# A change to a kernel

A Trainium2 kernel in Tile for eight cores. Each change is traced through the code before it is run; then its result is given, and at the end why.

## The inputs

From the reference program:

~~~python
kernel_name = 'mk_perceiver_d1_seqx_r4_88d1f6'
~~~

The reference program's inputs, by name, type and shape, before any split over the cores:

~~~text
x: bfloat16 [64, 64, 256]
ctx_1024: bfloat16 [64, 256, 256]
L0_xattn_Wq: bfloat16 [256, 1024]
L0_xattn_Wkv: bfloat16 [256, 2048]
L0_xattn_Wo: bfloat16 [1024, 256]
L0_xattn_bo: bfloat16 [256]
L0_attn_Wq: bfloat16 [256, 256]
L0_attn_Wk: bfloat16 [256, 256]
L0_attn_Wv: bfloat16 [256, 256]
L0_attn_ln_gamma: bfloat16 [256]
L0_attn_ln_beta: bfloat16 [256]
L0_ffn_w1: bfloat16 [1024, 256]
L0_ffn_conv_w: bfloat16 [1024, 1, 3]
L0_ffn_conv_b: bfloat16 [1024]
L0_ffn_w2: bfloat16 [256, 1024]
~~~

## The kernel

This version passes the check below.

~~~python
from concourse import bass, mybir
F32 = mybir.dt.float32
BF = mybir.dt.bfloat16
I32 = mybir.dt.int32
ALU = mybir.AluOpType
ACTF = mybir.ActivationFunctionType
AX = mybir.AxisListType
MAGIC = 12582912.0
def input_shard_spec():
    s = ("core_a", "core_b", "hbm")
    return {"x": (s, None, None), "ctx_1024": (s, None, None)}
class Kern:
    def __init__(self, tc, ins, outs):
        self.tc, self.nc, self.ins, self.outs = tc, tc.nc, ins, outs
    def load_weights(self):
        nc, ins, w = self.nc, self.ins, self.wp
        t = {}
        def tp(nm, shape, src):
            t[nm] = w.tile(shape, BF, name=nm)
            nc.sync.dma_start_transpose(t[nm][:], src)
        def mat(nm, shape, src, pat):
            t[nm] = w.tile(shape, BF, name=nm)
            nc.sync.dma_start(t[nm][:], src.rearrange(pat, p=128))
        def row(nm, key):
            t[nm] = w.tile([128, 256], BF, name=nm)
            nc.gpsimd.dma_start(t[nm][:], ins[key][:].rearrange("(o n) -> o n", o=1).broadcast_to((128, 256)))
        wkv = ins["L0_xattn_Wkv"][:, :]
        cv = ins["ctx_1024"][:, :, :].rearrange("b t d -> (b t) d")
        self.x4 = w.tile([128, 4, 256], BF, name="x4")
        nc.sync.dma_start(self.x4[:], ins["x"][:, :, :].rearrange("(i b) t d -> (b t) i d", i=4))
        tp("cx0", [128, 2, 512], cv[0:512, :])
        mat("wq", [128, 2, 1024], ins["L0_xattn_Wq"][:, :], "(c p) n -> p c n")
        tp("wkT", [128, 8, 256], wkv[:, 0:1024])
        mat("wv", [128, 2, 1024], wkv[:, 1024:2048], "(c p) n -> p c n")
        tp("cx1", [128, 2, 512], cv[512:1024, :])
        mat("wo", [128, 8, 256], ins["L0_xattn_Wo"][:, :], "(j p) n -> p j n")
        row("bo", "L0_xattn_bo")
        for k in ("Wq", "Wk", "Wv"):
            tp("a" + k, [128, 2, 256], ins["L0_attn_" + k][:, :])
        tp("w1", [128, 2, 1024], ins["L0_ffn_w1"][:, :])
        tp("w2", [128, 8, 256], ins["L0_ffn_w2"][:, :])
        t["cw"] = w.tile([128, 1024, 3], BF, name="cw")
        nc.sync.dma_start(t["cw"][:].rearrange("p c k -> p (c k)"),
                            ins["L0_ffn_conv_w"][:, 0, :].rearrange("(o c) k -> o (c k)", o=1).broadcast_to((128, 3072)))
        row("gam", "L0_attn_ln_gamma")
        row("bet", "L0_attn_ln_beta")
        self.cbz = w.tile([128, 1024], BF, name="cbz")
        nc.gpsimd.memset(self.cbz[:], 0.0)
        nc.gpsimd.dma_start(self.cbz[0:1, :], ins["L0_ffn_conv_b"][:].rearrange("(o n) -> o n", o=1))
        tp("cx2", [128, 2, 512], cv[1024:1536, :])
        tp("cx3", [128, 2, 512], cv[1536:2048, :])
        self.t = t
        self.wkT = t["wkT"]
        self.aT = {k: t["a" + k] for k in ("Wq", "Wk", "Wv")}
    def consts(self):
        nc, w = self.nc, self.wp
        self.idf = w.tile([128, 128], F32, name="idf")
        nc.gpsimd.memset(self.idf[:], 1.0)
        nc.gpsimd.affine_select(out=self.idf[:], in_=self.idf[:], pattern=[[-1, 128]], base=0,
                                channel_multiplier=1, compare_op=ALU.is_equal, fill=0.0)
        self.idb = w.tile([128, 128], BF, name="idb")
        nc.vector.tensor_copy(self.idb[:], self.idf[:])
        self.ones = w.tile([128, 128], F32, name="ones")
        nc.vector.memset(self.ones[:], 1.0)
        self.halfb = w.tile([128, 128], BF, name="halfb")
        nc.vector.memset(self.halfb[:], 0.5)
        self.mhalf = w.tile([128, 1], F32, name="mhalf")
        nc.vector.memset(self.mhalf[:], -0.5)
        io = w.tile([128, 64], I32, name="io")
        d0 = w.tile([128, 64], F32, name="d0")
        d1 = w.tile([128, 64], F32, name="d1")
        self.dist = w.tile([128, 64], F32, name="dist")
        for b in range(2):
            sl = slice(64 * b, 64 * b + 64)
            nc.gpsimd.iota(io[sl, :], pattern=[[1, 64]], base=0, channel_multiplier=-1)
        nc.vector.tensor_copy(d0[:], io[:])
        nc.vector.tensor_scalar(out=d1[:], in0=d0[:], scalar1=-1.0, scalar2=None, op0=ALU.mult)
        nc.vector.tensor_tensor(out=d0[:], in0=d0[:], in1=d1[:], op=ALU.max)
        nc.vector.tensor_scalar(out=self.dist[:], in0=d0[:], scalar1=1.0 / 1024.0, scalar2=None, op0=ALU.mult)
    def tern_scale(self, src, name):
        nc, w = self.nc, self.wp
        s = w.tile([128, 4], F32, name=name + "_s")
        for q in range(4 if name == "w1s" else 0):
            nc.vector.tensor_reduce(out=s[:, q:q + 1], in_=src[:, q * 512:(q + 1) * 512], axis=AX.X, op=ALU.add, apply_absolute_value=True)
        for q in range(0 if name == "w1s" else 4):
            junk = self.bg.tile([128, 512], BF, name="junk")
            nc.scalar.activation(out=junk[:], in_=src[:, q * 512:(q + 1) * 512], func=ACTF.Abs, accum_out=s[:, q:q + 1])
        ps = self.bank("n")
        for q in range(4):
            nc.tensor.matmul(ps[:, 0:1], self.ones[:], s[:, q:q + 1], start=(q == 0), stop=(q == 3))
        m = w.tile([128, 1], F32, name=name + "_m")
        nc.vector.tensor_scalar(out=m[:], in0=ps[:, 0:1], scalar1=1.0 / 262144.0, scalar2=1e-5, op0=ALU.mult, op1=ALU.max)
        hp = w.tile([128, 1], F32, name=name + "_hp")
        hn = w.tile([128, 1], F32, name=name + "_hn")
        nc.vector.tensor_scalar(out=hp[:], in0=m[:], scalar1=0.5, scalar2=None, op0=ALU.mult)
        nc.vector.tensor_scalar(out=hn[:], in0=m[:], scalar1=-0.5, scalar2=None, op0=ALU.mult)
        return m, hp, hn
    def ternary(self, src, hp, hn, out, v):
        nc = self.nc
        a = self.bg.tile([128, 2048], BF, name="tern", tag="th")
        nc.vector.tensor_scalar(out=a[:], in0=src, scalar1=hn[:], scalar2=v, op0=ALU.is_lt, op1=ALU.mult)
        nc.vector.tensor_scalar(out=out, in0=src, scalar1=hp[:], scalar2=v, op0=ALU.is_gt, op1=ALU.mult)
        nc.vector.tensor_tensor(out=out, in0=out, in1=a[:], op=ALU.subtract)
    def tr(self, out, in_):
        self.nc.tensor.transpose(out, in_, self.idb[:])
    def prep_rest(self):
        nc, w, t = self.nc, self.wp, self.t
        w1, w2 = t["w1"][:].rearrange("p c n -> p (c n)"), t["w2"][:].rearrange("p j n -> p (j n)")
        self.m1, hp, hn = self.tern_scale(w1, "w1s")
        yield
        t1 = t["w1"]
        self.ternary(w1, hp, hn, w1, 0.5)
        self.w1T = w.tile([128, 3, 2, 1024], BF, name="w1T")
        for k in (1, 0, 2):
            for c in range(2):
                for n in range(2):
                    ns = slice(n * 512, n * 512 + 512)
                    nc.gpsimd.tensor_tensor(out=self.w1T[:, k, c, ns], in0=t1[:, c, ns], in1=t["cw"][:, ns, k], op=ALU.mult)
        yield
        self.m2, hp, hn = self.tern_scale(w2, "w2s")
        yield
        self.w2T = t["w2"]
        self.ternary(w2, hp, hn, w2, 1.0)
        yield
    def rstd(self, var, tag):
        nc, s = self.nc, self.sm
        rs = s.tile([128, 1], F32, name=tag + "rs")
        ve = s.tile([128, 1], F32, name=tag + "ve")
        nc.vector.tensor_scalar(out=ve[:], in0=var, scalar1=1e-5, scalar2=None, op0=ALU.add)
        nc.gpsimd.tensor_tensor(out=rs[:], in0=ve[:], in1=self.mhalf[:], op=ALU.pow)
        return rs
    def stats(self, src, tag):
        nc, s = self.nc, self.sm
        st = s.tile([128, 6], F32, name=tag + "st")
        nc.vector.bn_stats(out=st[:], in_=src)
        ag = s.tile([128, 2], F32, name=tag + "ag")
        nc.vector.bn_aggr(out=ag[:], in_=st[:])
        return ag
    def ln(self, src, out, tag):
        nc, s = self.nc, self.sm
        st = s.tile([128, 6], F32, name=tag + "st")
        nc.vector.bn_stats(out=st[:], in_=src)
        ag = s.tile([128, 2], F32, name=tag + "ag")
        nc.vector.bn_aggr(out=ag[:], in_=st[:])
        rs = self.rstd(ag[:, 1:2], tag)
        nc.vector.tensor_scalar(out=out, in0=src, scalar1=ag[:, 0:1], scalar2=rs[:], op0=ALU.subtract, op1=ALU.mult)
    def bank(self, tag, dt=F32):
        if len(tag) > 1:
            self.nb = getattr(self, "nb", 0) + 1
            tag = tag[self.nb % len(tag)]
        return self.ps.tile([128, 512] if dt == F32 else [128, 1024], dt, name="ps" + tag, tag=tag, bufs=self.banks[tag])
    def front(self, i, d):
        nc, s, b, t = self.nc, self.sm, self.bg, self.t
        cxT = d["cxT"] = t["cx%d" % i]
        xn = self.xn[i]
        tags = ["f", "a"] if i == 0 else ["f"]
        nb = [0]
        def bank(dt=F32):
            nb[0] += 1
            return self.bank(tags[nb[0] % len(tags)], dt)
        def evac(dst, src):
            self.evn += 1
            (nc.vector.tensor_copy if self.evn % (2, 4, 16, 16)[i] == 0 else nc.scalar.copy)(dst, src)
        xnT = self.trans2(xn, "xnT", "f")
        qT = b.tile([128, 8, 128], BF, name="qT", bufs=1)
        for hh in range(2):
            ps = bank()
            for j in range(hh * 4, hh * 4 + 4):
                for c in range(2):
                    nc.tensor.matmul(ps[:, (j % 4) * 128:(j % 4 + 1) * 128], t["wq"][:, c, j * 128:(j + 1) * 128], xnT[:, c, :], start=(c == 0), stop=(c == 1))
            evac(qT[:, hh * 4:hh * 4 + 4], ps[:].rearrange("p (j n) -> p j n", j=4))
            yield
        qp = d["qp"] = b.tile([128, 2, 2, 8, 2, 64], BF, name="qp")
        for hh in range(2):
            for c in range(2):
                pp = [bank() for _ in range(2)]
                for j in range(4):
                    for par in range(2):
                        jj = hh * 4 + j
                        nc.tensor.matmul(pp[par][:, j * 128:(j + 1) * 128], self.wkT[par * 64:par * 64 + 64, jj, c * 128:(c + 1) * 128],
                                         qT[par * 64:par * 64 + 64, jj, :], start=True, stop=True)
                for par in range(2):
                    evac(qp[:, c, hh, par * 4:par * 4 + 4].rearrange("p a b q -> p (a b q)"), pp[par][:])
                yield
        d["nv"] = 0
        V = d["V"] = b.tile([128, 4, 16, 65], BF, name="V")
        nc.gpsimd.memset(V[:, :, :, 64:65], 1.0)
        for n in range(2):
            for k in range(4):
                ps = bank()
                for c in range(2):
                    nc.tensor.matmul(ps[:], cxT[:, c, k * 128:(k + 1) * 128], t["wv"][:, c, n * 512:(n + 1) * 512], start=(c == 0), stop=(c == 1))
                evac(V[:, k, n * 8:n * 8 + 8, 0:64], ps[:].rearrange("p (h d) -> p h d", h=8))
                d["nv"] = n * 4 + k + 1
                yield
    def back(self, i, d, safe=False):
        nc, s, b, t = self.nc, self.sm, self.bg, self.t
        cxT, qp, V, x = d["cxT"], d["qp"], d["V"], self.x4[:, i]
        tags, nb = ("bf" if i == 3 else "b"), [0]
        def bank(dt=F32):
            nb[0] += 1
            return self.bank(tags[nb[0] % len(tags)], dt)
        xb = b.tile([128, 256], F32, name="xb")
        nc.gpsimd.tensor_tensor(out=xb[:], in0=x, in1=t["bo"][:], op=ALU.add)
        PT = b.tile([128, 4, 2, 8, 64], BF, name="PT")
        o = b.tile([128, 16, 64], BF, name="o", bufs=1)
        for hh in range(2):
            if safe:
                self.safe_probs(hh, qp, cxT, PT)
            for k in range(0 if safe else 4):
                ps = bank()
                for c in range(2):
                    nc.tensor.matmul(ps[:], cxT[:, c, k * 128:(k + 1) * 128], qp[:, c, hh, :, k // 2, :], start=(c == 0), stop=(c == 1))
                nc.scalar.activation(out=PT[:, k, hh].rearrange("p a q -> p (a q)"), in_=ps[:], func=ACTF.Exp, scale=0.125)
                yield
            while d["nv"] < hh * 4 + 4:
                yield
            for g in range(2):
                po = bank()
                for hl in range(4):
                    h = hh * 8 + g * 4 + hl
                    for bb in range(2):
                        for kc in range(2):
                            nc.tensor.matmul(po[bb * 64:bb * 64 + 64, hl * 65:hl * 65 + 65], PT[:, bb * 2 + kc, hh, (h % 2) * 4 + (h % 8) // 2, :],
                                             V[:, bb * 2 + kc, h, :], start=(kc == 0), stop=(kc == 1))
                pv = po[:, 0:260].rearrange("p (h e) -> p h e", h=4)
                h0 = hh * 8 + g * 4
                r = self.sums[:, i, h0:h0 + 4]
                nc.vector.reciprocal(out=r, in_=pv[:, :, 64])
                nc.vector.tensor_tensor(out=o[:, h0:h0 + 4, :], in0=pv[:, :, 0:64],
                                        in1=r.rearrange("p (h o) -> p h o", o=1).broadcast_to((128, 4, 64)), op=ALU.mult)
                yield
        oT = b.tile([128, 8, 128], BF, name="oT", bufs=1)
        pp = bank(BF)
        of = o[:].rearrange("p h d -> p (h d)")
        for j in range(8):
            self.tr(pp[:, j * 128:(j + 1) * 128], of[:, j * 128:(j + 1) * 128])
        nc.vector.tensor_copy(oT[:].rearrange("p j n -> p (j n)"), pp[:])
        yield
        pw = bank()
        for j in range(8):
            nc.tensor.matmul(pw[:, 0:256], oT[:, j], t["wo"][:, j], start=(j == 0), stop=(j == 7))
        x1 = b.tile([128, 256], F32, name="x1")
        nc.vector.tensor_tensor(out=x1[:], in0=pw[:, 0:256], in1=xb[:], op=ALU.add)
        d["x1"] = x1
        yield
    def safe_probs(self, hh, qp, cxT, PT):
        nc, s, b = self.nc, self.sm, self.bg
        for g in range(4):
            ps = self.bank("f")
            for u in range(2):
                for bb in range(2):
                    for c in range(2):
                        nc.tensor.matmul(ps[bb * 64:bb * 64 + 64, u * 256:u * 256 + 256], qp[:, c, hh, g * 2 + u, bb, :],
                                         cxT[:, c, bb * 256:bb * 256 + 256], start=(c == 0), stop=(c == 1))
            mx = s.tile([128, 2], F32, name="mx")
            nc.vector.tensor_reduce(out=mx[:], in_=ps[:].rearrange("p (u k) -> p u k", u=2), axis=AX.X, op=ALU.max)
            nc.vector.tensor_scalar(out=mx[:], in0=mx[:], scalar1=-0.125, scalar2=None, op0=ALU.mult)
            P = b.tile([128, 2, 256], BF, name="P", tag="P2")
            for u in range(2):
                nc.scalar.activation(out=P[:, u], in_=ps[:, u * 256:u * 256 + 256], func=ACTF.Exp, bias=mx[:, u:u + 1], scale=0.125)
            pp = self.bank("n", BF)
            for u in range(2):
                for kc in range(2):
                    self.tr(pp[:, (u * 2 + kc) * 128:(u * 2 + kc + 1) * 128], P[:, u, kc * 128:(kc + 1) * 128])
            for u in range(2):
                for bb in range(2):
                    nc.vector.tensor_copy(PT[:, bb * 2:bb * 2 + 2, hh, g * 2 + u, :],
                                          pp[:, u * 256:u * 256 + 256].rearrange("p (k a q) -> p k a q", k=2, a=2)[:, :, bb, :])
    def trans2(self, src, name, tag):
        nc = self.nc
        o = self.bg.tile([128, 2, 128], BF, name=name)
        pp = self.bank(tag, BF)
        for c in range(2):
            self.tr(pp[:, c * 128:(c + 1) * 128], src[:, c * 128:(c + 1) * 128])
        nc.vector.tensor_copy(o[:], pp[:, 0:256].rearrange("p (c n) -> p c n", c=2))
        return o
    def attn(self, i, x1, out, safe=False):
        tag = ("a", "a", "a", "fb")[i]
        nc, s, b, t = self.nc, self.sm, self.bg, self.t
        y = b.tile([128, 256], BF, name="y")
        self.ln(x1[:], y[:], "l2")
        xb = b.tile([128, 256], F32, name="x1b", tag="xb")
        nc.gpsimd.tensor_tensor(out=xb[:], in0=x1[:], in1=t["bet"][:], op=ALU.add)
        yield
        yT = self.trans2(y, "yT", tag)
        yield
        pq = []
        for k in ("Wq", "Wk"):
            pq.append(self.bank(tag))
            for ec in range(2):
                for c in range(2):
                    nc.tensor.matmul(pq[-1][:, ec * 128:(ec + 1) * 128], self.aT[k][:, c, ec * 128:(ec + 1) * 128], yT[:, c], start=(c == 0), stop=(c == 1))
        qs, ks = (1, 0) if safe else (0, 1)
        k2 = b.tile([128, 2, 128], BF, name="k2")
        nc.vector.tensor_copy(k2[:].rearrange("p c n -> p (c n)"), pq[ks][:, 0:256])
        q2 = b.tile([128, 2, 2, 2, 64], BF, name="q2")
        for par in range(2):
            nc.scalar.activation(out=q2[:, :, :, par, :], in_=pq[qs][:, 0:256].rearrange("p (c b k) -> p c b k", c=2, b=2),
                                 func=ACTF.Copy, scale=self.pmask[:, par:par + 1])
        pv = self.bank(tag)
        for c in range(2):
            nc.tensor.matmul(pv[:, 0:256], yT[:, c], self.aT["Wv"][:, c, :], start=(c == 0), stop=(c == 1))
        v2 = b.tile([128, 16, 17], BF, name="v2")
        nc.gpsimd.memset(v2[:, :, 16:17], 1.0)
        nc.scalar.copy(v2[:, :, 0:16], pv[:, 0:256].rearrange("p (h d) -> p h d", h=16))
        yield
        S = b.tile([128, 4, 4, 64], F32, name="S", tag="th")
        for i4 in range(4):
            pb = self.bank(tag)
            for ec in range(2):
                for bb in range(2):
                    nc.tensor.matmul(pb[bb * 64:bb * 64 + 64, ec * 128:(ec + 1) * 128], k2[i4 * 32:i4 * 32 + 32, ec, bb * 64:bb * 64 + 64],
                                     q2[i4 * 32:i4 * 32 + 32, ec, bb].rearrange("p r k -> p (r k)"), start=True, stop=True,
                                     tile_position=(i4 * 32, bb * 64))
            nc.vector.tensor_tensor(out=S[:, i4], in0=pb[:, 0:256].rearrange("p (e k) -> p e k", e=4),
                                    in1=self.dist[:].rearrange("p (o k) -> p o k", o=1).broadcast_to((128, 4, 64)), op=ALU.mult)
        yield
        if safe:
            P = self.safe_self_probs(S)
        else:
            P = b.tile([128, 4, 4, 64], BF, name="P2")
        po = self.bank(tag)
        for u in range(2):
            if not safe:
                nc.scalar.activation(out=P[:, 2 * u:2 * u + 2].rearrange("p a b q -> p (a b q)"),
                                     in_=S[:, 2 * u:2 * u + 2].rearrange("p a b q -> p (a b q)"), func=ACTF.Exp)
            for i4 in (2 * u, 2 * u + 1):
                for e in range(4):
                    h = (e // 2) * 8 + i4 * 2 + e % 2
                    for bb in range(2):
                        bs = slice(bb * 64, bb * 64 + 64)
                        nc.tensor.matmul(po[bs, h * 17:(h + 1) * 17], P[bs, i4, e, :], v2[bs, h, :], start=True, stop=True,
                                         tile_position=(bb * 64, bb * 64))
        yield
        pov = po[:, 0:272].rearrange("p (h e) -> p h e", h=16)
        r = self.sums[:, i, 16:32]
        nc.vector.reciprocal(out=r, in_=pov[:, :, 16])
        ao = b.tile([128, 16, 16], F32, name="ao")
        nc.vector.tensor_tensor(out=ao[:], in0=pov[:, :, 0:16], in1=r.rearrange("p (h o) -> p h o", o=1).broadcast_to((128, 16, 16)), op=ALU.mult)
        yield
        af = ao[:].rearrange("p h d -> p (h d)")
        ag = self.stats(af, "l3")
        rs = self.rstd(ag[:, 1:2], "l3")
        nc.vector.scalar_tensor_tensor(out=af, in0=af, scalar=ag[:, 0:1], in1=t["gam"][:], op0=ALU.subtract, op1=ALU.mult)
        x2 = b.tile([128, 256], F32, name="x2")
        nc.vector.scalar_tensor_tensor(out=x2[:], in0=af, scalar=rs[:], in1=xb[:], op0=ALU.mult, op1=ALU.add)
        out.append(x2)
        yield
    def safe_self_probs(self, S):
        nc, s, b = self.nc, self.sm, self.bg
        Sf = S[:].rearrange("p a e k -> p (a e) k")
        mx = s.tile([128, 16], F32, name="mx2")
        nc.vector.tensor_reduce(out=mx[:], in_=Sf, axis=AX.X, op=ALU.max)
        nc.vector.tensor_tensor(out=Sf, in0=Sf, in1=mx[:].rearrange("p (h o) -> p h o", o=1).broadcast_to((128, 16, 64)), op=ALU.subtract)
        Pq = b.tile([128, 16, 64], BF, name="Pq", tag="P2")
        nc.scalar.activation(out=Pq[:], in_=Sf, func=ACTF.Exp)
        P = b.tile([128, 4, 4, 64], BF, name="P2")
        for half in range(2):
            pp = self.bank("n")
            for e in range(8):
                for bb in range(2):
                    bs = slice(bb * 64, bb * 64 + 64)
                    nc.tensor.matmul(pp[bs, e * 64:(e + 1) * 64], Pq[bs, half * 8 + e, :], self.idb[bs, bs], start=True, stop=True,
                                     tile_position=(bb * 64, bb * 64))
            nc.vector.tensor_copy(P[:, half * 2:half * 2 + 2].rearrange("p a e q -> p (a e q)"), pp[:])
        return P
    def bias(self, tag):
        phs = []
        for n in range(2):
            phs.append(self.bank(tag))
            self.nc.tensor.matmul(phs[n][:], self.halfb[:], self.cbz[:, n * 512:n * 512 + 512], start=True, stop=False)
        return phs
    def ffn(self, i, x2, res):
        tag = ("n", "n", "a", "fb")[i]
        nc, s, b, t = self.nc, self.sm, self.bg, self.t
        ag = self.stats(x2[:], "l4")
        rs = self.rstd(ag[:, 1:2], "l4")
        z = b.tile([128, 256], F32, name="z")
        nc.vector.tensor_scalar(out=z[:], in0=x2[:], scalar1=ag[:, 0:1], scalar2=None, op0=ALU.subtract)
        am = s.tile([128, 1], F32, name="am")
        nc.vector.tensor_reduce(out=am[:], in_=z[:], axis=AX.X, op=ALU.max, apply_absolute_value=True)
        nc.vector.tensor_scalar(out=am[:], in0=am[:], scalar1=rs[:], scalar2=1e-5, op0=ALU.mult, op1=ALU.max)
        sc = s.tile([128, 1], F32, name="sc")
        nc.vector.reciprocal(out=sc[:], in_=am[:])
        nc.vector.tensor_scalar(out=sc[:], in0=sc[:], scalar1=rs[:], scalar2=127.0, op0=ALU.mult, op1=ALU.mult)
        dq = s.tile([128, 1], F32, name="dq")
        nc.vector.tensor_scalar(out=dq[:], in0=am[:], scalar1=self.m1[:], scalar2=1.0 / 127.0, op0=ALU.mult, op1=ALU.mult)
        nc.vector.tensor_scalar(out=z[:], in0=z[:], scalar1=sc[:], scalar2=MAGIC, op0=ALU.mult, op1=ALU.add)
        zq = b.tile([128, 256], BF, name="zq")
        nc.vector.tensor_scalar(out=zq[:], in0=z[:], scalar1=MAGIC, scalar2=dq[:], op0=ALU.subtract, op1=ALU.mult)
        zT = b.tile([128, 3, 2, 2, 64], BF, name="zT")
        nc.gpsimd.memset(zT[:], 0.0)
        yield
        if i == 3:
            phs = self.bias(tag)
        pp = self.bank(tag, BF)
        for c in range(2):
            self.tr(pp[:, c * 128:(c + 1) * 128], zq[:, c * 128:(c + 1) * 128])
        pv = pp[:, 0:256].rearrange("p (c b n) -> p c b n", c=2, b=2)
        nc.vector.tensor_copy(zT[:, 1], pv)
        nc.scalar.copy(zT[:, 0, :, :, 1:64], pv[:, :, :, 0:63])
        nc.scalar.copy(zT[:, 2, :, :, 0:63], pv[:, :, :, 1:64])
        yield
        if i < 3:
            phs = self.bias(tag)
        h = b.tile([128, 1024], F32, name="h", tag="th")
        ah = s.tile([128, 2], F32, name="ah")
        for n in range(2):
            ns = slice(n * 512, n * 512 + 512)
            ph = phs[n]
            for k in (1, 0, 2):
                for c in range(2):
                    nc.tensor.matmul(ph[:], zT[:, k, c].rearrange("p b n -> p (b n)"), self.w1T[:, k, c, ns], start=False, stop=(k == 2 and c == 1))
            nc.scalar.activation(out=h[:, ns], in_=ph[:], func=ACTF.Tanh)
            nc.vector.scalar_tensor_tensor(out=h[:, ns], in0=h[:, ns], scalar=1.0, in1=ph[:], op0=ALU.add, op1=ALU.mult)
            nc.vector.tensor_reduce(out=ah[:, n:n + 1], in_=h[:, ns], axis=AX.X, op=ALU.max, apply_absolute_value=True)
            yield
        am = s.tile([128, 1], F32, name="am2")
        nc.vector.tensor_scalar(out=am[:], in0=ah[:, 0:1], scalar1=ah[:, 1:2], scalar2=1e-5, op0=ALU.max, op1=ALU.max)
        nc.vector.tensor_scalar(out=am[:], in0=am[:], scalar1=1.0 / 127.0, scalar2=None, op0=ALU.mult)
        sc = s.tile([128, 1], F32, name="sc2")
        nc.vector.reciprocal(out=sc[:], in_=am[:])
        dq = s.tile([128, 1], F32, name="dq2")
        nc.vector.tensor_tensor(out=dq[:], in0=am[:], in1=self.m2[:], op=ALU.mult)
        hq = b.tile([128, 1024], BF, name="hq")
        hT = b.tile([128, 8, 128], BF, name="hT")
        pp = self.bank(tag, BF)[:].rearrange("p (j n) -> p j n", j=8)
        for n in range(2):
            ns = slice(n * 512, n * 512 + 512)
            nc.vector.tensor_scalar(out=h[:, ns], in0=h[:, ns], scalar1=sc[:], scalar2=MAGIC, op0=ALU.mult, op1=ALU.add)
            nc.scalar.activation(out=hq[:, ns], in_=h[:, ns], func=ACTF.Copy, bias=-MAGIC)
            for j in range(4 * n, 4 * n + 4):
                self.tr(pp[:, j], hq[:, j * 128:(j + 1) * 128])
        yield
        nc.vector.tensor_copy(hT[:, 0:4], pp[:, 0:4])
        nc.scalar.copy(hT[:, 4:8], pp[:, 4:8])
        pf = self.bank(tag)
        for j in range(8):
            nc.tensor.matmul(pf[:, 0:256], hT[:, j], self.w2T[:, j], start=(j == 0), stop=(j == 7))
        nc.vector.scalar_tensor_tensor(out=res, in0=pf[:, 0:256], scalar=dq[:], in1=x2[:], op0=ALU.mult, op1=ALU.add)
    def run(self):
        tc, nc = self.tc, self.nc
        with tc.sbuf_pool(name="w", bufs=1) as self.wp, tc.sbuf_pool(name="sm", bufs=3) as self.sm, \
                tc.sbuf_pool(name="bg", bufs=2) as self.bg, tc.sbuf_pool(name="sm3", bufs=2) as self.sm3, \
                tc.sbuf_pool(name="bg3", bufs=1) as self.bg3, tc.psum_pool(name="ps", bufs=1) as self.ps:
            self.banks = {"f": 2, "b": 2, "a": 2, "n": 2}
            with tc.block(schedule_with_timeline_sim=True):
                warm = self.wp.tile([128, 512], BF, name="warm")
                nc.vector.memset(warm[:], 0.0)
                wps = self.bank("b")
                for _ in range(16):
                    nc.tensor.matmul(wps[:], warm[:, 0:128], warm[:], start=True, stop=True)
                self.load_weights()
                self.consts()
                self.pmask = self.wp.tile([128, 2], F32, name="pmask")
                for par in range(2):
                    nc.vector.tensor_reduce(out=self.pmask[:, par:par + 1],
                                            in_=self.idf[:].rearrange("p (a r d) -> p a r d", a=4, r=2)[:, :, par, :],
                                            axis=AX.XY, op=ALU.add)
                self.xn = []
                for i in range(4):
                    xn = self.wp.tile([128, 256], BF, name="xn%d" % i)
                    self.ln(self.x4[:, i], xn[:], "l1")
                    self.xn.append(xn)
                self.sums = self.wp.tile([128, 4, 32], F32, name="sums")
                flag = self.wp.tile([128, 2], BF, name="flag")
                flags = self.wp.tile([128, 8, 2], BF, name="flags")
                bad = self.wp.tile([128, 1], I32, name="bad")
                mine = [self.wp.tile([128, 256], BF, name="mine%d" % i) for i in range(4)]
                every = [self.wp.tile([128, 8, 256], BF, name="every%d" % i) for i in range(4)]
                ov = self.outs[0][:, :, :].rearrange("(r i b) t d -> i (b t) r d", r=8, i=4)
                with tc.collective(replica_groups=[list(range(8))], shared_outs=[e[:] for e in every] + [flags[:]], sems=5) as cc:
                    ds = [{} for _ in range(4)]
                    self.evn = 0
                    def fronts():
                        for i in range(4):
                            yield from self.front(i, ds[i])
                            ds[i]["front"] = True
                    def backs():
                        for i in range(4):
                            while "qp" not in ds[i] or "V" not in ds[i]:
                                yield
                            yield from self.back(i, ds[i])
                    def attns():
                        for i in range(4):
                            while "x1" not in ds[i] or not self.ready:
                                yield
                            o = []
                            if i < 3:
                                yield from self.attn(i, ds[i]["x1"], o)
                                ds[i]["x2"] = o[0]
                        pools = self.sm, self.bg
                        self.sm, self.bg = self.sm3, self.bg3
                        with tc.high_priority():
                            for _ in self.attn(3, ds[3]["x1"], o):
                                pass
                            for _ in self.ffn(3, o[0], mine[3][:]):
                                pass
                        self.sm, self.bg = pools
                        self.done = True
                        rf = self.sums[:].rearrange("p i h -> p (i h)")
                        ok = self.bg.tile([128, 128], F32, name="ok", tag="ao")
                        nc.vector.tensor_scalar(out=ok[:], in0=rf, scalar1=1e-25, scalar2=None, op0=ALU.is_ge)
                        nc.vector.scalar_tensor_tensor(out=ok[:], in0=rf, scalar=1e25, in1=ok[:], op0=ALU.is_le, op1=ALU.mult)
                        okm = self.sm.tile([128, 1], F32, name="okm")
                        nc.vector.tensor_reduce(out=okm[:], in_=ok[:], axis=AX.X, op=ALU.min)
                        nc.vector.tensor_copy(flag[:], okm[:].broadcast_to((128, 2)))
                        cc.remote_dma_broadcast_einops(flags[:], flag[:], remote_sem=cc.sems[4], repeat="R p f -> S p R f")
                        cc.wait_inc(cc.sems[4], 16, acquire=[flags[:]])
                        nc.vector.tensor_reduce(out=okm[:], in_=flags[:], axis=AX.XY, op=ALU.min)
                        pk = self.bank("f")
                        nc.tensor.matmul(pk[:, 0:1], self.ones[:], okm[:], start=True, stop=True)
                        nc.vector.tensor_scalar(out=bad[:], in0=pk[:, 0:1], scalar1=127.5, scalar2=None, op0=ALU.is_lt)
                    def ffns():
                        for i in range(4):
                            if i < 3:
                                while "x2" not in ds[i]:
                                    yield
                                yield from self.ffn(i, ds[i]["x2"], mine[i][:])
                            while i == 3 and not self.done:
                                yield
                            cc.remote_dma_broadcast_einops(every[i][:], mine[i][:], remote_sem=cc.sems[i], repeat="R p f -> S p R f")
                            cc.wait_inc(cc.sems[i], 16, acquire=[every[i][:]])
                            nc.sync.dma_start(out=ov[i], in_=every[i][:])
                    def prep():
                        yield from self.prep_rest()
                        self.ready = True
                    self.ready = self.done = False
                    F, B, A, N, P = fronts(), backs(), attns(), ffns(), prep()
                    for _ in range(6):
                        next(F)
                    live = [(B, 1), (F, 1), (P, 4), (A, 2), (N, 2)]
                    rnd = 0
                    while live:
                        rnd += 1
                        for g in list(live):
                            if rnd % g[1] == 0 and next(g[0], live) is live:
                                live.remove(g)
            rv = nc.values_load(bad[0:1, 0:1], min_val=0, max_val=1)
            with tc.If(rv > 0, preferred_fallthrough_block=False):
                self.fallback(mine, every, ov)
    def fallback(self, mine, every, ov):
        tc, nc = self.tc, self.nc
        for i in range(4):
            d, o = {}, []
            for g in (self.front(i, d), self.back(i, d, True)):
                for _ in g:
                    pass
            for _ in self.attn(i, d["x1"], o, True):
                pass
            for _ in self.ffn(i, o[0], mine[i][:]):
                pass
        with tc.collective(replica_groups=[list(range(8))], shared_outs=[e[:] for e in every], sems=4) as cc:
            for i in range(4):
                cc.remote_dma_broadcast_einops(every[i][:], mine[i][:], remote_sem=cc.sems[i], repeat="R p f -> S p R f")
            for i in range(4):
                cc.wait_inc(cc.sems[i], 16, acquire=[every[i][:]])
                nc.sync.dma_start(out=ov[i], in_=every[i][:])
def kernel(tc, ins, outs):
    Kern(tc, ins, outs).run()
~~~

## The check

Each version is built for the chip and then run in the instruction-level simulator with its race detector on. The run must end, and the outputs must be finite and agree with the reference within bounds. A version can fail by a data race, a semaphore race, a deadlock, NaN or inf, wrong values, a read of memory that it has not written, or a refusal by the build. The simulator fills memory that was never written with NaN and refuses most reads of bytes that still belong to an earlier tile. Tile gives a tile its slot at its first write; tiles of one tag take their slots in the order in which the code first writes them, while other ready work may be reordered; a deadlock over slots is found when the kernel is built.

## Change 1, to the kernel above

~~~diff
--- before.py
+++ after.py
@@ -161,38 +161,43 @@
         def evac(dst, src):
             self.evn += 1
             (nc.vector.tensor_copy if self.evn % (2, 4, 16, 16)[i] == 0 else nc.scalar.copy)(dst, src)
-        xnT = self.trans2(xn, "xnT", "f")
-        qT = b.tile([128, 8, 128], BF, name="qT", bufs=1)
-        for hh in range(2):
-            ps = bank()
-            for j in range(hh * 4, hh * 4 + 4):
+        def queries():
+            xnT = self.trans2(xn, "xnT", "f")
+            qT = b.tile([128, 8, 128], BF, name="qT", bufs=1)
+            for hh in range(2):
+                ps = bank()
+                for j in range(hh * 4, hh * 4 + 4):
+                    for c in range(2):
+                        nc.tensor.matmul(ps[:, (j % 4) * 128:(j % 4 + 1) * 128], t["wq"][:, c, j * 128:(j + 1) * 128], xnT[:, c, :], start=(c == 0), stop=(c == 1))
+                evac(qT[:, hh * 4:hh * 4 + 4], ps[:].rearrange("p (j n) -> p j n", j=4))
+                yield
+            qp = d["qp"] = b.tile([128, 2, 2, 8, 2, 64], BF, name="qp")
+            for hh in range(2):
                 for c in range(2):
-                    nc.tensor.matmul(ps[:, (j % 4) * 128:(j % 4 + 1) * 128], t["wq"][:, c, j * 128:(j + 1) * 128], xnT[:, c, :], start=(c == 0), stop=(c == 1))
-            evac(qT[:, hh * 4:hh * 4 + 4], ps[:].rearrange("p (j n) -> p j n", j=4))
-            yield
-        qp = d["qp"] = b.tile([128, 2, 2, 8, 2, 64], BF, name="qp")
-        for hh in range(2):
-            for c in range(2):
-                pp = [bank() for _ in range(2)]
-                for j in range(4):
+                    pp = [bank() for _ in range(2)]
+                    for j in range(4):
+                        for par in range(2):
+                            jj = hh * 4 + j
+                            nc.tensor.matmul(pp[par][:, j * 128:(j + 1) * 128], self.wkT[par * 64:par * 64 + 64, jj, c * 128:(c + 1) * 128],
+                                             qT[par * 64:par * 64 + 64, jj, :], start=True, stop=True)
                     for par in range(2):
-                        jj = hh * 4 + j
-                        nc.tensor.matmul(pp[par][:, j * 128:(j + 1) * 128], self.wkT[par * 64:par * 64 + 64, jj, c * 128:(c + 1) * 128],
-                                         qT[par * 64:par * 64 + 64, jj, :], start=True, stop=True)
-                for par in range(2):
-                    evac(qp[:, c, hh, par * 4:par * 4 + 4].rearrange("p a b q -> p (a b q)"), pp[par][:])
-                yield
-        d["nv"] = 0
-        V = d["V"] = b.tile([128, 4, 16, 65], BF, name="V")
-        nc.gpsimd.memset(V[:, :, :, 64:65], 1.0)
-        for n in range(2):
-            for k in range(4):
-                ps = bank()
-                for c in range(2):
-                    nc.tensor.matmul(ps[:], cxT[:, c, k * 128:(k + 1) * 128], t["wv"][:, c, n * 512:(n + 1) * 512], start=(c == 0), stop=(c == 1))
-                evac(V[:, k, n * 8:n * 8 + 8, 0:64], ps[:].rearrange("p (h d) -> p h d", h=8))
-                d["nv"] = n * 4 + k + 1
-                yield
+                        evac(qp[:, c, hh, par * 4:par * 4 + 4].rearrange("p a b q -> p (a b q)"), pp[par][:])
+                    d["nq"] = hh + c
+                    yield
+        def values():
+            d["nv"] = 0
+            V = d["V"] = b.tile([128, 4, 16, 65], BF, name="V")
+            nc.gpsimd.memset(V[:, :, :, 64:65], 1.0)
+            for n in range(2):
+                for k in range(4):
+                    ps = bank()
+                    for c in range(2):
+                        nc.tensor.matmul(ps[:], cxT[:, c, k * 128:(k + 1) * 128], t["wv"][:, c, n * 512:(n + 1) * 512], start=(c == 0), stop=(c == 1))
+                    evac(V[:, k, n * 8:n * 8 + 8, 0:64], ps[:].rearrange("p (h d) -> p h d", h=8))
+                    d["nv"] = n * 4 + k + 1
+                    yield
+        for g in ((values(), queries()) if i else (queries(), values())):
+            yield from g
     def back(self, i, d, safe=False):
         nc, s, b, t = self.nc, self.sm, self.bg, self.t
         cxT, qp, V, x = d["cxT"], d["qp"], d["V"], self.x4[:, i]
@@ -205,6 +210,8 @@
         PT = b.tile([128, 4, 2, 8, 64], BF, name="PT")
         o = b.tile([128, 16, 64], BF, name="o", bufs=1)
         for hh in range(2):
+            while d.get("nq", 0) < hh + 1:
+                yield
             if safe:
                 self.safe_probs(hh, qp, cxT, PT)
             for k in range(0 if safe else 4):
~~~

### Trace

1. The diff, in order.
   - Hunk 1 splits the body of `front` into two inner generators. `queries()` holds `xnT`, `qT`, `qp`. `values()` holds `d["nv"]`, `V` and the `wv` matmuls. Tags `xnT`, `qT`, `qp`, `V` (SBUF pool `bg`) and PSUM tags `f`/`a` are touched; shapes and indices are as before. A new counter is `d["nq"] = hh + c`.
   - The closing loop runs `queries(), values()` for i = 0 and `values(), queries()` for i = 1 to 3.
   - Hunk 2 adds to `back`, at the top of each `hh` trip, `while d.get("nq", 0) < hh + 1: yield`.
   - No semaphore, tile shape or engine instruction is added.

2. Names in the new scopes. `queries` uses `xn`, `t`, `b`, `bank`, `evac`, `d`, all bound in `front` before either generator runs. `xnT`, `qT` and `qp` are used only inside `queries`, and `V` and `cxT` in `values`. `cxT = d["cxT"]` is set at the first `next`, before either runs. Nothing is left unbound.

3. Does `hh + c` announce a half of `qp` before it is complete? The four trips (hh, c) give (0,0)→0, (0,1)→1, (1,0)→1, (1,1)→2. `back` at hh = 0 needs 1, so both `qp[:, 0, 0]` and `qp[:, 1, 0]` have been evacuated in code by then. At hh = 1 it needs 2, reached only after (1,1). The value 1 at (1,0) is a repeat and releases nothing. Each evac precedes its assignment in the same step, so every read of `qp` is traced after its writes and Tile sees the dependency.

4. Can `back` begin without its names? `backs` loops `while "qp" not in ds[i] or "V" not in ds[i]`. For i ≥ 1, `V` appears first and `qp` after the two `qT` steps; `d["V"]` exists when `back` unpacks it. The old test on `V` used to imply a finished `qp` and now does not, which is exactly what `nq` replaces.

5. Rounds of the driver. Six `next(F)` consume 2 + 4 yields, so for i = 0 `nq` = 2 before round 1.
   - F: values(0) in rounds 1–8. Front 1: values 9–16, `qT` 17–18, `qp` 19–22. Front 2: values 23–30, `qT` 31–32, `qp` 33–36. Front 3: values 37–44, `qT` 45–46, `qp` 47–50.
   - B: back 0 in rounds 2–15. Back 1 enters at 20, finds `nq` = 0, and runs from 21 to 34. Back 2 enters at 35 with `nq` = 1 from round 34 and runs to 48. Back 3 enters at 49 with `nq` = 1 from round 48 and runs to 62.
   - The hh = 1 tests are reached at rounds 27, 41 and 55, with `nq` = 2 from 22, 36 and 50. F always progresses, so the new loop ends.

6. Could the new order of `V` before `qp` lock a slot? `V` and `qp` have two slots each. V(2) is first written in round 23; V(0) is last read in round 13. V(3) starts at 37; V(1) is last read at 32. qp(2) starts at 33 against qp(0) read until 11; qp(3) starts at 47 against qp(1) read until 30. Every releasing read stands earlier in the code than the write that wants the slot.

7. `qT` has one slot: qT(i) is read only within `queries(i)`, all traced before qT(i+1). `xnT` is alike with two. `o` and `oT`, one slot each, are consumed in the same `back`. `PT(2)` starts at 35, long after PT(0)'s last read in 13.

8. Tag `xb` is shared by `back` and `attn`, and the delayed backs alter its sequence. `prep` finishes at round 20 (every fourth round), so attn 0 starts at 20, attn 1 at 34 and attn 2 at 48, where x1(2) is set in the same round by B, which runs before A.
   - New order of first writes: back 0 (2), back 1 (20), x1b 0 (20), x1b 1 (34), back 2 (35), x1b 2 (48), back 3 (49).
   - Last reads: back 0 at 15, back 1 at 34, x1b 0 at 32, x1b 1 at 46, back 2 at 48.
   - Whichever free slot each takes: x1b 0 can follow back 0, x1b 1 can follow x1b 0 or back 1 (read in 34 by B before A writes), back 2 the other of these, x1b 2 can follow x1b 1 or back 2 (read in 48 by B before A writes), back 3 the other of these. Each wait looks backward in the code, so no cycle forms.

9. Tag `x1`, two slots: x1(2) is written at 48 and x1(0) is read in round 20; x1(3) is written at 62 and x1(1) read in 34. Attn 3 is traced in round 62 after B has issued x1(3), under its own `sm3`/`bg3` pools. The A and N rounds come out as 20–32, 34–46, 48–60, 62, so the `th` sequence of S, h and the ternary tiles is undisturbed.

10. PSUM. Front 3 and back 3 both use `f` in rounds 49–50. Each back step fills and evacuates its bank before yielding; a `queries` step takes two `f` banks, `pp`, and evacuates both before yielding. No `f` tile is held over a yield, so the two `f` slots suffice. Front 0 alone uses `a` and finishes in round 8, ahead of attn 0.
    The Trainium skill's PSUM page says `first_mm` clears bits of the whole bank on the quadrants written. The four j groups per bank in `queries` each complete both c matmuls before the next starts, so a later clear touches only finished groups; the order inside the bank was kept.

11. The counter `evn` changes which engine does a given evacuation, through `self.evn % (2, 4, 16, 16)[i]`. Both choices copy PSUM to SBUF and compute the same bf16, and Tile places the waits.

12. Uninitialised bytes: `V[:, :, :, 64:65]` is memset and columns 0:64 are written for all k and n before `nv` reaches 8. `back` still waits on `d["nv"] < hh * 4 + 4`. By round 25 front 1 already has `nv` = 8. Moving values earlier needs `cx1`–`cx3` and `wv`, all loaded by instructions traced in `load_weights`.

13. Fallback: `front(i, d)` is drained first, giving `nq` = 2 and `nv` = 8, so `back(..., True)` never loops there. The collective and its five semaphores are untouched.

14. Weighing: the riskiest new access is `back`'s read of `qp[:, c, hh]` while `queries` is still filling the tile. It is closed by `while d.get("nq", 0) < hh + 1` together with `d["nq"] = hh + c`. The reordered `xb` slots are second and resolve backward. The remaining doubt is the scheduler's own order with shared slots. The forecast is a pass.

Verdict before the run: it passes the check (chance of passing: 90 in 100).

### Result

The version passed the check.

## Why change 1 passed

A near version read memory that it had not written, or went out of bounds:

~~~text
concourse.bass_interp.WorkerFailure: Worker process crashed during simulation: 1 (exit code 1), 2 (exit code 1), 3 (exit code 1), 4 (exit code 1), 5 (exit code 1), 6 (exit code 1), 7 (exit code 1), 8 (exit code 1)
Worker 1 raised RuntimeError: Attempt to read data for sbuf tensor qp_610 (id: 95) accessed memory that's uninitialized
(The other workers' errors are in this exception's `raised`, and on stderr.)
~~~

From that version to this one:

~~~diff
--- before.py
+++ after.py
@@ -183,4 +183,5 @@
                     for par in range(2):
                         evac(qp[:, c, hh, par * 4:par * 4 + 4].rearrange("p a b q -> p (a b q)"), pp[par][:])
+                    d["nq"] = hh + c
                     yield
         def values():
@@ -210,4 +211,6 @@
         o = b.tile([128, 16, 64], BF, name="o", bufs=1)
         for hh in range(2):
+            while d.get("nq", 0) < hh + 1:
+                yield
             if safe:
                 self.safe_probs(hh, qp, cxT, PT)
~~~

The weak point is `back`'s entry test. `while "qp" not in ds[i] or "V" not in ds[i]` used to imply a finished `qp`, because `V` was created after all four `qp` trips. For i ≥ 1 `V` now comes first, and `d["qp"]` appears in the same step as trip (hh, c) = (0, 0).

The driver calls B before F. Front 1 runs that trip in round 19, and back 1 enters in round 20, before F traces (0, 1). Its first matmuls read `qp[:, c, hh, :, k // 2, :]` for c = 0 and 1, so the c = 1 half has no writer yet in the code. Tile by itself makes a read wait only for writes already traced, so nothing covers that half.

The near version lacks only `d["nq"] = hh + c` and the `while d.get("nq", 0) < hh + 1` loop, and it stopped on uninitialized `qp_610`. The message names the tensor but not the instruction; back 1's c = 1 read in round 20 is the first of its kind in the code. Without the loop back 1 ends a round sooner, so back 2 and back 3 enter in rounds 34 and 48, each also after only one trip, and repeat the same read.

With the counter, trips give 0, 1, 1, 2: hh = 0 waits for both c of its half, and hh = 1 waits for all four. Back 1 then starts reading in round 21. The rule comes from the code order and the message.

On a chip. No chip run of this version is shown, and a pass in the simulator leaves that open.

The trace in hindsight. The forecast was right. Steps 3 and 5 decided it: 0, 1, 1, 2 against `hh + 1`, and back 1 held in round 20, the very round where the near version first goes wrong.

Step 9 is false in "The A and N rounds come out as 20–32, 34–46, 48–60, 62": those are A's rounds. N starts when `x2` is set, so ffn 0 takes 34–44, ffn 1 48–58 and ffn 2 62–72.

Step 10 is false in "No `f` tile is held over a yield": with tag `"fb"`, `ffn(3)` holds `phs` over yields. `attns` drains it in one loop, so no driver round falls between. Its "both use `f` in rounds 49–50" is also wrong for round 50: with tags `"bf"` back 3 takes `f` in 49 and `b` in 50, so the two share `f` only in 49.

The pass settles step 14's doubt about the scheduler and shared slots, for this build.

To carry over. When producer steps are reordered in interleaved generators, check whether a consumer's test that a name exists was also standing for completed writes. If so, run the driver's rounds by hand and confirm a counter covers every slice the first read takes.
